# A change to a kernel

A Trainium2 kernel in Tile. Each change is traced through the code before it is run; then its result is given, and at the end why.

## The kernel

This version passes the check below.

~~~python
from collections import deque
from contextlib import ExitStack
import concourse.bass as bass
import concourse.tile as tile
from concourse import mybir
from concourse.bass import ts
from concourse._compat import with_exitstack
F32 = mybir.dt.float32
F32R = mybir.dt.float32r
U8 = mybir.dt.uint8
AF = mybir.ActivationFunctionType
ALU = mybir.AluOpType
PSUM = bass.MemoryType.PSUM
@with_exitstack
def lstm_ffn(ctx: ExitStack, tc: tile.TileContext, x, cond, wx_d, wh_d, b_d, k0_d, k1_d, k2_d, s0_d, s1_d, s2_d, out):
    nc = tc.nc
    P = 128
    N, T, D = x.shape
    H = cond.shape[1]
    G = 4 * H
    NQ = 4
    HQ = H // NQ
    F0 = k0_d.shape[1]
    F1 = k1_d.shape[1]
    FC0, FC1 = F0 // P, F1 // P
    NM = G // P
    SB = 16
    NB = T // SB
    TB = SB * N
    SH = 4
    PER_STEP = 12
    LAG = SB + 1
    WARM_UP = 9
    const = ctx.enter_context(tc.tile_pool(name="const", bufs=1))
    xpool = ctx.enter_context(tc.tile_pool(name="x", bufs=4))
    gpool = ctx.enter_context(tc.tile_pool(name="xg", bufs=NB))
    apool = ctx.enter_context(tc.tile_pool(name="act", bufs=24))
    hpool = ctx.enter_context(tc.tile_pool(name="hist", bufs=2))
    cell = ctx.enter_context(tc.tile_pool(name="cell", bufs=2))
    upool = ctx.enter_context(tc.tile_pool(name="bits", bufs=4))
    ps_g = ctx.enter_context(tc.tile_pool(name="ps_g", bufs=2, space=PSUM))
    ps_f = ctx.enter_context(tc.tile_pool(name="ps_f", bufs=4, space=PSUM))
    ps_o = ctx.enter_context(tc.tile_pool(name="ps_o", bufs=2, space=PSUM))
    ctx.enter_context(tc.manual_schedule())
    def act(shape, dtype, name):
        return apool.tile(shape, dtype, tag="act", name=name)
    xq = {}
    def load_x(i, half, engines):
        t = xq[i, half] = xpool.tile([P, SB // 2, HQ], F32, tag="x", name=f"x{i}_{half}")
        t0 = i * SB + half * (SB // 2)
        for q in range(NQ):
            engines[q % len(engines)].dma_start(
                out=t[q * N : (q + 1) * N], in_=x[:, t0 : t0 + SB // 2, ts(q, HQ)]
            )
    small = const.tile([P, 96], F32, name="small")
    b_raw, bias, warm = small[:, :32], small[:, 32:64], small[:, 64:66]
    nc.vector.memset(b_raw, 0.0)
    nc.vector.memset(warm, 0.0)
    wh = const.tile([P, 2, G], F32, name="wh")
    w0 = const.tile([P, 2, F0], F32R, name="w0")
    w1 = const.tile([P, FC0, F1], F32R, name="w1")
    w2 = const.tile([P, 2, FC1, P], F32R, name="w2")
    idle = const.tile([P, 512], mybir.dt.bfloat16, name="idle")
    nc.vector.memset(idle, 0.0)
    wx_rows = wx_d.rearrange("(q b j) g -> q j b g", q=NQ, b=2)
    wx_first = [act([P, 2, H], F32, f"wx_{g}") for g in range(2)]
    wx_rest = gpool.tile([P, 2, 2 * H], F32, tag="xg", name="wx_rest")
    wxf = wx_first + [wx_rest[:, :, ts(g, H)] for g in range(2)]
    def rows(t, q):
        return t[q * 32 : (q + 1) * 32]
    load_x(0, 0, [nc.sync, nc.scalar])
    for q in range(NQ):
        engine = (nc.sync, nc.scalar)[q % 2]
        engine.dma_start(out=rows(wx_first[0], q), in_=wx_rows[q, :, :, :H])
    load_x(0, 1, [nc.sync])
    for q in range(NQ):
        nc.scalar.dma_start(out=rows(wx_first[1], q), in_=wx_rows[q, :, :, ts(1, H)])
    nc.scalar.activation(warm[:, 1:], warm[:, :1], AF.Sigmoid)
    b_rows = b_d.rearrange("(g q b j) -> q g b j", g=4, q=NQ, b=2)
    for q in range(NQ):
        nc.sync.dma_start(out=b_raw[q * 32 : q * 32 + NM], in_=b_rows[q])
    for q in range(NQ):
        nc.sync.dma_start(out=rows(wx_rest, q), in_=wx_rows[q, :, :, 2 * H :])
    wh_rows = wh_d.rearrange("(q b j) g -> q j b g", q=NQ, b=2)
    for q in range(NQ):
        nc.sync.dma_start(out=rows(wh, q), in_=wh_rows[q])
    load_x(1, 0, [nc.sync])
    h_first = const.tile([P, HQ], F32, name="h_first")
    for q in range(NQ):
        nc.sync.dma_start(out=rows(h_first, q), in_=cond[:, ts(q, HQ)])
    load_x(1, 1, [nc.sync])
    scales = []
    for i, s_d in enumerate((s0_d, s1_d, s2_d)):
        s = const.tile([P, 1], F32, name=f"s{i}")
        nc.gpsimd.dma_start(out=s, in_=s_d.partition_broadcast(P))
        scales.append(s)
    k0_rows = k0_d.rearrange("(s q b j) g -> s q j b g", s=2, q=NQ, b=2)
    k0_bits = []
    for i in range(2):
        t = act([P, 2, F0], U8, f"k0_{i}")
        for q in range(NQ):
            nc.gpsimd.dma_start(out=rows(t, q), in_=k0_rows[i, q])
        k0_bits.append(t)
    sgn2, nsgn2, nsgn = [], [], []
    for i, s in enumerate(scales[:2]):
        g2 = const.tile([P, 1], F32, name=f"sgn2_{i}")
        nc.gpsimd.tensor_scalar(g2, s, 0.0, 4.0, ALU.is_ge, ALU.mult)
        nc.gpsimd.tensor_scalar(g2, g2, -2.0, 0.0, ALU.add, ALU.add)
        gn2 = const.tile([P, 1], F32, name=f"nsgn2_{i}")
        nc.gpsimd.tensor_scalar(gn2, g2, -1.0, 0.0, ALU.mult, ALU.add)
        gn = const.tile([P, 1], F32, name=f"nsgn_{i}")
        nc.gpsimd.tensor_scalar(gn, g2, -0.5, 0.0, ALU.mult, ALU.add)
        sgn2.append(g2)
        nsgn2.append(gn2)
        nsgn.append(gn)
    total = const.tile([P, 1], F32, name="total")
    nc.gpsimd.tensor_tensor(total, scales[0], sgn2[0], ALU.mult)
    nc.gpsimd.tensor_tensor(total, total, scales[1], ALU.mult)
    nc.gpsimd.tensor_tensor(total, total, sgn2[1], ALU.mult)
    nc.gpsimd.tensor_tensor(total, total, scales[2], ALU.mult)
    minus1 = const.tile([P, 1], F32, name="minus1")
    nc.gpsimd.memset(minus1, -1.0)
    k1_rows = k1_d.rearrange("(k p) f -> k p f", p=P)
    k2_rows = k2_d.rearrange("(k p) f -> p k f", p=P)
    bits = {}
    def load_bits(i):
        if i >= FC0 + 2:
            return
        t = bits[i] = upool.tile([P, 1024], U8, tag="bits", name=f"bits{i}")
        if i < FC0:
            nc.sync.dma_start(out=t, in_=k1_rows[i])
        else:
            nc.sync.dma_start(out=t.rearrange("p (k f) -> p k f", k=4), in_=k2_rows[:, ts(i - FC0, 4), :])
    def make_w0(k, half):
        cols = ts(half, F0 // 2)
        tmp = act([P, F0 // 2], F32, f"w0t{k}{half}")
        nc.scalar.activation(tmp, k0_bits[0][:, k, cols], AF.Identity, scale=sgn2[0])
        nc.vector.scalar_tensor_tensor(
            w0[:, k, cols], k0_bits[1][:, k, cols], nsgn2[0], tmp, ALU.mult, ALU.add
        )
    def make_w1(k):
        nc.scalar.activation(w1[:, k, :], bits[k], AF.Identity, bias=nsgn[1], scale=sgn2[1])
        load_bits(4 + k)
    def make_w2(k, m):
        nc.scalar.activation(
            w2[:, m, ts(k, 4)].rearrange("p k (q j) -> p k q j", q=NQ),
            bits[FC0 + k].rearrange("p (k q m j) -> p m k q j", k=4, q=NQ, m=2)[:, m],
            AF.Identity,
            bias=minus1,
            scale=2.0,
        )
    xT = {}
    def turn_x(i, half):
        full = act([P, SB // 2, 2, N], F32, f"xT{i}_{half}")
        nc.vector.transpose(
            full.rearrange("p t b n -> p (t b n)"), xq[i, half].rearrange("p t j -> p (t j)")
        )
        xT[i, half] = full
    wx = []
    def order_wx(g, copy):
        t = act([P, 2, 2, P], F32, f"wxo{g}")
        for k in range(2):
            copy(
                t[:, k].rearrange("p b (q j) -> p b q j", q=NQ),
                wxf[g][:, k, :].rearrange("p (q b j) -> p b q j", q=NQ, b=2),
            )
        wx.append(t)
    xg = {}
    def x_block(i):
        xg[i] = gpool.tile([P, SB, G // NQ], F32, tag="xg", name=f"xg{i}")
        side = 2 if i == 0 else 1
        for m0 in range(0, NM, side):
            ps = [ps_f.tile([P, 2, SB // 2, N], F32, tag="pf", name=f"px{i}_{m0 + j}") for j in range(side)]
            for half in range(2):
                for j in range(side):
                    g, b = divmod(m0 + j, 2)
                    for k in range(2):
                        nc.tensor.matmul(
                            ps[j][:, half],
                            wx[g][:, k, b, :],
                            xT[i, half][:, :, k, :],
                            start=(k == 0),
                            stop=(k == 1),
                            skip_group_check=True,
                        )
                        if k == 0:
                            yield 2
                    if half:
                        finish_x(i, m0 + j, ps[j])
                    yield 2
    def finish_x(i, m, p):
        out_t = xg[i]
        tmp = act([P, TB], F32, f"xb{i}_{m}")
        def turn(out_t=out_t, m=m, tmp=tmp):
            nc.vector.transpose(out_t[:, :, ts(m, 32)], tmp.rearrange("p (t n) -> p t n", n=N))
        def add_bias(m=m, p=p, tmp=tmp, turn=turn):
            nc.scalar.activation(
                tmp, p.rearrange("p h t n -> p (h t n)"), AF.Identity, bias=bias[:, m : m + 1]
            )
            on_vector(turn)
        on_scalar(add_bias)
    vector_queue, scalar_queue = deque(), deque()
    late = [False]
    def on_vector(f):
        vector_queue.append(f)
    def on_scalar(f):
        if late[0]:
            scalar_queue.append(f)
        else:
            f()
    def flush_vector(n=None):
        while vector_queue and n != 0:
            vector_queue.popleft()()
            n = None if n is None else n - 1
    wh_q = wh.rearrange("p k (g q j) -> p k q g j", g=4, q=NQ)
    hist, hparts = {}, {}
    def gates_from_h(t, hT):
        g = ps_g.tile([P, 4, HQ], F32, tag="gates", name=f"gates{t}")
        for k in range(2):
            for q in range(NQ):
                nc.tensor.matmul(
                    g[q * N : (q + 1) * N],
                    hT[:, k, :],
                    wh_q[:, k, q],
                    start=(k == 0),
                    stop=(k == 1),
                    skip_group_check=True,
                )
        return g
    def cell_step(t, g, c):
        a = cell.tile([P, 4, HQ], F32, tag="a", name=f"a{t}")
        nc.vector.tensor_tensor(
            a.rearrange("p g j -> p (g j)"), g.rearrange("p g j -> p (g j)"), xg[t // SB][:, t % SB, :], ALU.add
        )
        flush_vector()
        sig = cell.tile([P, 3, HQ], F32, tag="sig", name=f"sig{t}")
        nc.scalar.activation(sig, a[:, 0:3, :], AF.Sigmoid)
        cand = cell.tile([P, HQ], F32, tag="cand", name=f"cand{t}")
        nc.scalar.activation(cand, a[:, 3, :], AF.Tanh)
        while scalar_queue:
            scalar_queue.popleft()()
        kept = cell.tile([P, HQ], F32, tag="kept", name=f"kept{t}")
        nc.vector.tensor_mul(kept, sig[:, 1, :], c)
        new = cell.tile([P, HQ], F32, tag="new", name=f"new{t}")
        nc.vector.tensor_mul(new, sig[:, 0, :], cand)
        c = cell.tile([P, HQ], F32, tag="c", name=f"c{t}")
        nc.vector.tensor_add(c, kept, new)
        th = cell.tile([P, HQ], F32, tag="th", name=f"th{t}")
        nc.scalar.activation(th, c, AF.Tanh)
        h = cell.tile([P, HQ], F32, tag="h", name=f"h{t}")
        nc.vector.tensor_mul(h, sig[:, 2, :], th)
        i, s = divmod(t, SH)
        if s == 0:
            hist[i] = hpool.tile([P, 2, SH * N], F32, tag="hist", name=f"hist{i}")
        hT = hist[i][:, :, ts(s, N)]
        nc.vector.transpose(hT, h.rearrange("p (b j) -> p b j", b=2))
        return c, hT
    def split_h(i):
        b, s = divmod(i, SB // SH)
        if s == 0:
            hparts[b] = (
                hpool.tile([P, 2, TB], F32R, tag="hhi", name=f"hhi{b}"),
                hpool.tile([P, 2, TB], F32R, tag="hlo", name=f"hlo{b}"),
            )
        hi, lo = (p[:, :, ts(s, SH * N)] for p in hparts[b])
        full = hist.pop(i)
        nc.scalar.copy(hi, full)
        nc.vector.tensor_tensor(lo, full, hi, ALU.subtract)
    def evict(p, name):
        hi, lo = act([P, TB], F32R, f"{name}h"), act([P, TB], F32R, f"{name}l")
        nc.scalar.activation(hi, p, AF.Relu)
        on_vector(lambda: nc.vector.scalar_tensor_tensor(lo, p, 0.0, hi, ALU.max, ALU.subtract))
        return hi, lo
    def output(b, po):
        for half in range(2):
            o = act([P, SB // 2, 2, 32], F32, f"o{b}_{half}")
            for m in range(2):
                nc.vector.transpose(
                    o[:, :, m, :], po[m][:, ts(half, TB // 2)].rearrange("p (t n) -> p t n", n=N)
                )
                yield
            o = o.rearrange("p t m j -> p t (m j)")
            nc.vector.scalar_tensor_tensor(o, o, total, xq[b, half], ALU.mult, ALU.add)
            store(b, half, o, [nc.sync])
            yield
    def store(b, half, o, engines):
        t0 = b * SB + half * (SB // 2)
        for q in range(NQ):
            engines[q % len(engines)].dma_start(
                out=out[:, t0 : t0 + SB // 2, ts(q, HQ)], in_=o[q * N : (q + 1) * N]
            )
    def last_output(b, po, m, os):
        for half in range(2):
            if m == 0:
                os.append(act([P, SB // 2, 2, 32], F32, f"o{b}_{half}"))
            nc.vector.transpose(
                os[half][:, :, m, :], po[m][:, ts(half, TB // 2)].rearrange("p (t n) -> p t n", n=N)
            )
            o, res = os[half][:, :, m, :], xq[b, half][:, :, ts(m, 32)]
            if m == 0:
                nc.scalar.activation(o, o, AF.Identity, scale=total)
                nc.gpsimd.tensor_tensor(o, o, res, ALU.add)
            else:
                nc.vector.scalar_tensor_tensor(o, o, total, res, ALU.mult, ALU.add)
                store(b, half, os[half].rearrange("p t m j -> p t (m j)"), [nc.sync, nc.scalar, nc.gpsimd])
    def ffn_block(b):
        hi, lo = hparts.pop(b)
        a0 = []
        for m in range(FC0):
            p = ps_f.tile([P, TB], F32, tag="pf", name=f"p0_{b}_{m}")
            for n, (k, a) in enumerate(((0, hi), (0, lo), (1, hi), (1, lo))):
                nc.tensor.matmul(p, w0[:, k, ts(m, P)], a[:, k, :], start=(n == 0), stop=(n == 3))
                if n < 3:
                    yield 1
            a0.append(evict(p, f"a0_{b}_{m}"))
            yield 1
        flush_vector()
        for half in range(2):
            load_x(b, half, [nc.sync])
        po = [ps_o.tile([P, TB], F32, tag="po", name=f"po{b}_{m}") for m in range(2)]
        a1, os = {}, []
        def layer2(pairs):
            for m, k in pairs:
                for n in range(2):
                    nc.tensor.matmul(
                        po[m], w2[:, m, k], a1[k][n], start=(k == 0 and n == 0), stop=(k == FC1 - 1 and n == 1)
                    )
                    yield 1
                if k == FC1 - 1 and b == NB - 1:
                    last_output(b, po, m, os)
        p1 = {}
        order = [(m, k) for ks in (range(0, 6), range(6, FC0)) for m in (0, 1) for k in ks]
        order += [(m, k) for m in range(2, FC1) for k in range(FC0)]
        for m, k in order:
            if k == 0:
                p1[m] = ps_f.tile([P, TB], F32, tag="pf", name=f"p1_{b}_{m}")
            for n in range(2):
                nc.tensor.matmul(
                    p1[m],
                    w1[:, k, ts(m, P)],
                    a0[k][n],
                    start=(k == 0 and n == 0),
                    stop=(k == FC0 - 1 and n == 1),
                )
                if not (k == FC0 - 1 and n == 1):
                    yield 1
            if k == FC0 - 1:
                flush_vector()
                a1[m] = evict(p1.pop(m), f"a1_{b}_{m}")
                yield 1
                if m >= 2 and m < FC1 - 1:
                    yield from layer2([(0, m - 2), (1, m - 2)])
        last = FC1 - 1
        yield from layer2([(0, last - 2), (0, last - 1), (1, last - 2)])
        flush_vector()
        yield from layer2([(0, last), (1, last - 1), (1, last)])
        if b < NB - 1:
            outputs.append(output(b, po))
    outputs = deque()
    p_idle = ps_f.tile([P, TB], F32, tag="pf", name="p_idle")
    for n in range(WARM_UP):
        nc.tensor.matmul(p_idle, idle[:, :P], idle, start=True, stop=True)
    turn_x(0, 0)
    order_wx(0, nc.vector.tensor_copy)
    turn_x(0, 1)
    nc.vector.transpose(bias, b_raw)
    order_wx(1, nc.scalar.copy)
    for i in range(4):
        load_bits(i)
    hT = const.tile([P, 2, N], F32, name="hT_first")
    c = cell.tile([P, HQ], F32, tag="c", name="c_first")
    nc.vector.memset(c, 0.0)
    then = {
        1: lambda: order_wx(2, nc.scalar.copy),
        2: lambda: make_w0(0, 0),
        3: lambda: order_wx(3, nc.scalar.copy),
        4: lambda: make_w0(0, 1),
        5: lambda: turn_x(1, 0),
        6: lambda: nc.vector.transpose(hT, h_first.rearrange("p (b j) -> p b j", b=2)),
        7: lambda: turn_x(1, 1),
    }
    n = 0
    for _ in x_block(0):
        if vector_queue:
            flush_vector()
            n += 1
            if n in then:
                then[n]()
    def fill():
        for i in range(1, NB):
            yield from x_block(i)
        for b in range(NB):
            yield from ffn_block(b)
    chores = deque()
    chores += [lambda h=h: make_w0(1, h) for h in range(2)]
    chores += [lambda k=k: make_w1(k) for k in range(FC0)]
    chores += [lambda k=k, m=m: make_w2(k, m) for k in range(2) for m in range(2)]
    turns = {1: (2, 0), 3: (2, 1), 7: (3, 0), 9: (3, 1)}
    for i in (2, 3):
        for half in range(2):
            load_x(i, half, [nc.sync])
    work = fill()
    first = (NB - 1) * NM * 8
    done = 0
    for t in range(T):
        g = gates_from_h(t, hT)
        c, hT = cell_step(t, g, c)
        flush_vector()
        due = None
        if t in turns:
            turn_x(*turns[t])
        if chores and t % SH != SH - 1 and not LAG <= t < LAG + 3:
            due = chores.popleft()
        if outputs and next(outputs[0], "end") == "end":
            outputs.popleft()
        goal = (t + 1) * first // LAG if t < LAG else first + (t + 1 - LAG) * PER_STEP
        while done < goal:
            before = len(vector_queue)
            done += next(work)
            if due and len(vector_queue) > before:
                due()
                due, late[0] = None, True
            if len(vector_queue) > 1:
                flush_vector(1)
        late[0] = False
        if due:
            due()
        if t % SH == SH - 1:
            split_h(t // SH)
    for n, _ in enumerate(work):
        flush_vector()
        if outputs and n % 4 == 0 and next(outputs[0], "end") == "end":
            outputs.popleft()
_INS = [
    "x", "cond_1024", "L0_cond_Wx", "L0_cond_Wh", "L0_cond_b",
    "L0_ffn_k0", "L0_ffn_k1", "L0_ffn_k2", "L0_ffn_s0", "L0_ffn_s1", "L0_ffn_s2",
]
def kernel(**inputs):
    import numpy as _np
    import concourse.bacc as _bacc
    import concourse.tile as _tile
    from concourse import mybir as _mybir
    from concourse.bass_utils import run_bass_kernel_spmd as _run
    nc = _bacc.Bacc("TRN2", target_bir_lowering=False, num_devices=1)
    arrays, args = {}, []
    for name in _INS:
        a = _np.ascontiguousarray(inputs[name])
        arrays[f"in_{name}_dram"] = a
        args.append(nc.dram_tensor(f"in_{name}_dram", a.shape, _mybir.dt.from_np(a.dtype), kind="ExternalInput").ap())
    x = inputs["x"]
    args.append(nc.dram_tensor("out_dram", x.shape, _mybir.dt.float32, kind="ExternalOutput").ap())
    with _tile.TileContext(nc) as tc:
        lstm_ffn(tc, *args)
    r = _run(nc, [arrays], core_ids=[0])
    return r.results[0]["out_dram"]
~~~

## The check

Each version is built for the chip and then run in the instruction-level simulator with its race detector on. The run must end, and the outputs must be finite and agree with the reference within bounds. A version can fail by a data race, a semaphore race, a deadlock, NaN or inf, wrong values, a read of memory that it has not written, or a refusal by the build. The simulator fills memory that was never written with NaN and refuses most reads of bytes that still belong to an earlier tile. Tile gives a tile its slot at its first write; tiles of one tag take their slots in the order in which the code first writes them, while other ready work may be reordered; a deadlock over slots is found when the kernel is built. The race detector takes semaphore waits and drains, with what follows from them, as order. Queue order serves between TensorE's matmuls and transposes, except in the row-tile case below; on another engine it does not order a compute instruction's write after an earlier compute instruction's read, whatever the distance. It also counts as data races, when nothing orders them, two engines on one PSUM bank and 32-partition quadrant, reads included; two matmuls from different row tiles of one tiling mode into one bank and quadrant; and two Pool instructions in which different Q7 cores both read or both write the same 16 partitions, the cores being counted from each operand's start partition. A wait on an engine's compute instruction covers its earlier compute instructions. Most reads of SBUF or PSUM bytes last written under another tensor's name are refused, padding included.

## Change 1, to the kernel above

~~~diff
--- before.py
+++ after.py
@@ -30,7 +30,7 @@
     SH = 4
     PER_STEP = 12
     LAG = SB + 1
-    WARM_UP = 9
+    WARM_UP = 8
     const = ctx.enter_context(tc.tile_pool(name="const", bufs=1))
     xpool = ctx.enter_context(tc.tile_pool(name="x", bufs=4))
     gpool = ctx.enter_context(tc.tile_pool(name="xg", bufs=NB))
@@ -72,34 +72,33 @@
     for q in range(NQ):
         engine = (nc.sync, nc.scalar)[q % 2]
         engine.dma_start(out=rows(wx_first[0], q), in_=wx_rows[q, :, :, :H])
-    load_x(0, 1, [nc.sync])
-    for q in range(NQ):
-        nc.scalar.dma_start(out=rows(wx_first[1], q), in_=wx_rows[q, :, :, ts(1, H)])
+    load_x(0, 1, [nc.sync, nc.scalar])
     nc.scalar.activation(warm[:, 1:], warm[:, :1], AF.Sigmoid)
     b_rows = b_d.rearrange("(g q b j) -> q g b j", g=4, q=NQ, b=2)
     for q in range(NQ):
-        nc.sync.dma_start(out=b_raw[q * 32 : q * 32 + NM], in_=b_rows[q])
+        nc.gpsimd.dma_start(out=b_raw[q * 32 : q * 32 + NM], in_=b_rows[q])
+    for q in range(NQ):
+        nc.sync.dma_start(out=rows(wx_first[1], q), in_=wx_rows[q, :, :, ts(1, H)])
     for q in range(NQ):
         nc.sync.dma_start(out=rows(wx_rest, q), in_=wx_rows[q, :, :, 2 * H :])
     wh_rows = wh_d.rearrange("(q b j) g -> q j b g", q=NQ, b=2)
     for q in range(NQ):
         nc.sync.dma_start(out=rows(wh, q), in_=wh_rows[q])
-    load_x(1, 0, [nc.sync])
     h_first = const.tile([P, HQ], F32, name="h_first")
-    for q in range(NQ):
-        nc.sync.dma_start(out=rows(h_first, q), in_=cond[:, ts(q, HQ)])
-    load_x(1, 1, [nc.sync])
+    nc.gpsimd.dma_start(out=h_first, in_=cond.rearrange("n (q j) -> q n j", q=NQ))
     scales = []
     for i, s_d in enumerate((s0_d, s1_d, s2_d)):
         s = const.tile([P, 1], F32, name=f"s{i}")
         nc.gpsimd.dma_start(out=s, in_=s_d.partition_broadcast(P))
         scales.append(s)
+    load_x(1, 0, [nc.sync])
+    load_x(1, 1, [nc.sync])
     k0_rows = k0_d.rearrange("(s q b j) g -> s q j b g", s=2, q=NQ, b=2)
     k0_bits = []
     for i in range(2):
         t = act([P, 2, F0], U8, f"k0_{i}")
         for q in range(NQ):
-            nc.gpsimd.dma_start(out=rows(t, q), in_=k0_rows[i, q])
+            nc.sync.dma_start(out=rows(t, q), in_=k0_rows[i, q])
         k0_bits.append(t)
     sgn2, nsgn2, nsgn = [], [], []
     for i, s in enumerate(scales[:2]):
@@ -302,7 +301,7 @@
                 nc.gpsimd.tensor_tensor(o, o, res, ALU.add)
             else:
                 nc.vector.scalar_tensor_tensor(o, o, total, res, ALU.mult, ALU.add)
-                store(b, half, os[half].rearrange("p t m j -> p t (m j)"), [nc.sync, nc.scalar, nc.gpsimd])
+                store(b, half, os[half].rearrange("p t m j -> p t (m j)"), [nc.sync, nc.scalar])
     def ffn_block(b):
         hi, lo = hparts.pop(b)
         a0 = []
@@ -372,9 +371,7 @@
     nc.vector.memset(c, 0.0)
     then = {
         1: lambda: order_wx(2, nc.scalar.copy),
-        2: lambda: make_w0(0, 0),
         3: lambda: order_wx(3, nc.scalar.copy),
-        4: lambda: make_w0(0, 1),
         5: lambda: turn_x(1, 0),
         6: lambda: nc.vector.transpose(hT, h_first.rearrange("p (b j) -> p b j", b=2)),
         7: lambda: turn_x(1, 1),
@@ -392,7 +389,7 @@
         for b in range(NB):
             yield from ffn_block(b)
     chores = deque()
-    chores += [lambda h=h: make_w0(1, h) for h in range(2)]
+    chores += [lambda h=h: make_w0(k, h) for k in range(2) for h in range(2)]
     chores += [lambda k=k: make_w1(k) for k in range(FC0)]
     chores += [lambda k=k, m=m: make_w2(k, m) for k in range(2) for m in range(2)]
     turns = {1: (2, 0), 3: (2, 1), 7: (3, 0), 9: (3, 1)}
~~~

### Trace

**Step 1. Hunks.**
- `WARM_UP` 9 to 8: one idle matmul fewer into `p_idle` (tag `pf`).
- `load_x(0, 1)` is split over sync and scalar. `wx_first[1]` moves to sync, and `b_raw` moves to the gpsimd queue.
- `h_first` becomes one gpsimd DMA with a rearranged `cond`. `load_x(1, *)` moves below the scale loads.
- The `k0_bits` loads move from gpsimd to sync (tag `act`).
- The final `store` uses two queues instead of three.
- `then` loses entries 2 and 4, which were `make_w0(0, 0)` and `make_w0(0, 1)`.
- The `make_w0` chore list is rewritten over `k` and `h` (tile `w0`, `act` temporaries).

**Step 2. Shapes.** `h_first.rearrange("p (b j) -> p b j", b=2)` feeds 32-wide transposes, so HQ = 64, H = 256, G = 1024 and NM = 8. Four groups of N partitions fill 128, so N = 32. `turns` reaches block 3, which fits NB = 4 and T = 64. `bits` tiles are 1024 wide, so F1 = 1024 and FC1 = 8. `range(6, FC0)` fits FC0 = 8, F0 = 1024.

**Step 3. Warm-up.** The eight matmuls each have `start=True` and write all of `p_idle`, which nobody reads. The operand `idle` is written by `nc.vector.memset(idle, 0.0)`. One matmul fewer leaves no value undefined.

**Step 4. Bias load on gpsimd.** `b_raw` is memset on VectorE, then eight rows per quadrant are written by DMA, then `nc.vector.transpose(bias, b_raw)` reads everything. Is the DMA ordered after the memset from another queue? They overlap in one tile, so the tracked write-after-write gives a semaphore, and the transpose waits for the DMA. Rows 8 to 31 of each quadrant hold the memset's zeros. There is no cast, so either kind of DMA is legal.

**Step 5. `h_first` in one DMA.** The destination is [128, 64] and the source is [4, 32, 64] from `"n (q j) -> q n j"`. Flattened, element (q, n, j) goes to partition 32q + n, column j. The old loop put `cond[:, ts(q, HQ)]` into `rows(h_first, q)`, the same placement. Could the unequal ranks be refused? `b_rows[q]` is [4, 2, 32] into [8, 32] in the passing kernel, so a merged leading dimension is accepted by the same call. The SBUF side is a plain partition-first pattern, so the Trainium skill's warning on partition steps in later dims (DMA: Bandwidth & Descriptors) is not met by the pattern as written. The outermost source count of 4 only limits the engine count.

**Step 6. Queue moves.** `load_x(0, 1, [nc.sync, nc.scalar])` writes four disjoint partition groups. `wx_first[1]` is read by `order_wx(1, nc.scalar.copy)` later in the code and waits for the sync DMAs. The order of first writes in tag `x` is still (0,0), (0,1), (1,0), (1,1). The `k0` tiles are uint8 to uint8 and still take `act` slots before `xT0_0`. None of these DMAs waits for a slot, so the sync queue cannot block on its own later entries.

**Step 7. `act` slots.** `k0_bits` now stays live until the fourth chore, at t = 4. Around that point live tiles are four `wxo`, four `xT` at most, two `k0`, one `w0t` and a few `xb`, roughly 12 to 14 of 24. No slot deadlock arises.

**Step 8. `then`.** Keys 1, 3, 5, 6, 7 keep their numbers, and `n` counts every flush regardless. `order_wx(2, ...)` still precedes the use of `wx[2]` at m0 = 4. `hT` is written at 6, before `gates_from_h(0, hT)`.

**Step 9. Final store.** `engines[q % 2]` sends four disjoint partition groups. Each waits for `scalar_tensor_tensor` on `os[half]`, and for the Pool add covering the m = 0 columns. Dropping gpsimd removes no needed wait.

**Step 10. Chore timing.** Chores run when `t % SH != SH - 1 and not LAG <= t < LAG + 3`: t = 0, 1, 2, 4, 5, 6, 8, 9, 10, 12, 13, 14, 16, then 20, 21, 22. There are now 4 + 8 + 4 = 16. The w0 chores fall at 0, 1, 2, 4; `make_w1` at 5 through 14; `make_w2` at 16, 20, 21, 22. FFN work begins at t = 17. The first layer-2 matmul comes after 32 + 32 + 16 = 80 matmuls, which at 12 per step is t = 23. Each chore slot is therefore early enough, provided that each chore writes what its position suggests.

**Step 11. What the w0 chores write.** The line is `chores += [lambda h=h: make_w0(k, h) for k in range(2) for h in range(2)]`. Only `h` is bound as a default. Is `k` captured by value? The neighbouring lines write `lambda k=k:` and `lambda k=k, m=m:`, but this one leaves `k` free. It is the comprehension's own variable, shared by all four closures, and the comprehension has finished before any lambda is called. Its value is then 1. No function named `k` or argument intervenes.

The four calls at t = 0, 1, 2, 4 are therefore `make_w0(1, 0)`, `make_w0(1, 1)`, `make_w0(1, 0)`, `make_w0(1, 1)`. `w0[:, 1, :]` is written twice with the same values.

**Step 12. Other writers of `w0[:, 0, :]`.** The old writers were `then[2]` and `then[4]`, both deleted. `w0 = const.tile([P, 2, F0], F32R, name="w0")` has no memset and no DMA. `make_w0` is its only writer, with `w0[:, k, cols]`. So `w0[:, 0, 0:1024]`, 4096 bytes per partition, is never written.

**Step 13. First reader.** At t = 17 `ffn_block(0)` issues, for m = 0, n = 0, `(k, a) = (0, hi)`: `nc.tensor.matmul(p, w0[:, 0, 0:128], a[:, 0, :], start=True, ...)`. Its stationary operand is 128 x 128 never-written values. `w0` does have a slot from the k = 1 writes, so the tile itself exists and no slot or build error need intervene. The bytes are NaN fill, in a pool with `bufs=1` and no earlier tile. If the read itself were let through, the NaN would go into `p`, then through `evict` towards the output.

**Step 14. Weighing.** Placement, queues, slots and chore timing all close. The unbound `k` leaves half of `w0` unwritten on every schedule, and the first FFN matmul reads it. The primary forecast is a read of never-written memory; the same event reported as NaN is the nearest alternative. Wrong finite values are unlikely, since the fill is NaN.

Verdict before the run: it reads memory that it has not written, or goes out of bounds (chance of passing: 2 in 100).

### Result

The version read memory that it had not written, or went out of bounds.

~~~text
RuntimeError: Attempt to read data for sbuf tensor w0_91 (id: 8) accessed memory that's uninitialized
~~~

## Trying a fix

Steps 11 to 13 found this fault. The message's `w0_91` is the tile `w0`; its uninitialized bytes are `w0[:, 0, :]`, since the chore lambda leaves `k` free and all four calls use `k` = 1. A repair has to bind `k` in each closure.

~~~diff
--- before.py
+++ after.py
@@ -390,5 +390,5 @@
             yield from ffn_block(b)
     chores = deque()
-    chores += [lambda h=h: make_w0(k, h) for k in range(2) for h in range(2)]
+    chores += [lambda k=k, h=h: make_w0(k, h) for k in range(2) for h in range(2)]
     chores += [lambda k=k: make_w1(k) for k in range(FC0)]
     chores += [lambda k=k, m=m: make_w2(k, m) for k in range(2) for m in range(2)]
~~~

With `k=k` the four chores at t = 0, 1, 2 and 4 write both halves of `w0[:, 0, :]` and of `w0[:, 1, :]`, all before the first FFN matmul at t = 17. The number and order of chores and of `act` tiles stay as they were in the failing version. What remains is a second fault that the refused read hid, such as one in the moved DMAs or the single `h_first` load; the trace found none. Chance of passing: 91 in 100.

The patched version passed the check.

The run confirms that binding `k=k` cures the fault: the check passes with the chore list still holding all four `make_w0` calls, and nothing of the change is given up. It adds no order beyond what the written halves need. The try said that a repair has to bind `k` in each closure, which is too strict: lambdas that call `make_w0` with literal arguments, as the old `then` entries did, would also write both halves. The moved DMAs, the single `h_first` load and the two-queue `store` passed only together, so no hunk is proven alone. The patched version was not run on a chip.

## Why change 1 failed

Python's closure rule, visible in the code, decides the case: a name that a lambda leaves free is looked up when the lambda is called, and the lambdas of one comprehension share its variables. Before the change, `then` made the `k = 0` calls with literal arguments, and the old chore line had only `h` to bind.

The message does not name the instruction, so the first matmul of `ffn_block(0)` is the likely reader.

By the code a chip would be harmed too: half of the first FFN layer's weights would be whatever SBUF held, giving wrong results. Not run on a chip.

The trace in hindsight. The forecast was right, for the right cause. Steps 11 and 12 decided it: `k` "is then 1", and `make_w0` is the only writer of `w0`. Recounted: chore slots 0, 1, 2, 4, 5, 6, 8, 9, 10, 12, 13, 14, 16, 20, 21, 22 make 16; the first layer-2 matmul is the 81st, at t = 23.

Step 2 rests FC0 = 8, NB = 4 and T = 64 on what "fits"; the shapes are not printed, and the finding does not need them. Step 5 leaned on the passing call for unequal ranks. The patched version keeps the single `h_first` DMA, so the build's acceptance of it is settled. Step 7's conclusion that no slot deadlock arises is also borne out by the pass; its count of live tiles is not tested by it.

To carry over. When calls with fixed arguments are folded into deferred lambdas over one or more loop variables, check that each variable's value is fixed when its lambda is made, for instance as a default. Then list which index of the tile each deferred call writes, against the first read of each index.
